# A change to a kernel

A Trainium2 kernel in Tile for eight cores. Each change is traced through the code before it is run; then its result is given, and at the end why.

## The reference

~~~python
import numpy as np
import jax
import jax.numpy as jnp
def _softmax(x, axis=-1):
    return jax.nn.softmax(x, axis=axis)
def _gelu(x):
    return jax.nn.gelu(x, approximate=True)
def _silu(x):
    return jax.nn.silu(x)
def _sigmoid(x):
    return jax.nn.sigmoid(x)
def _layernorm(x, axis=-1, eps=1e-5):
    m = jnp.mean(x, axis=axis, keepdims=True)
    v = jnp.var(x, axis=axis, keepdims=True)
    return (x - m) / jnp.sqrt(v + eps)
def _scatter_add(tgt, idx, src, axis=0):
    return tgt.at[idx].add(src)
def _segment_sum(src, seg, n):
    return jax.ops.segment_sum(src, seg, n)
kernel_name = 'mk_rec_standalone_d1_rec_724ae1'
def setup_float32(seed: int = 0):
    np.random.seed(seed)
    _w = jnp.asarray
    def _rec_inputs():
        import jax
        import jax.numpy as jnp
        _rk = jax.random.key(0)
        r_feature_emb = 7.22013e-05 + 1.00017 * jax.random.normal(jax.random.fold_in(_rk, 1), (4096, 32, 64), jnp.float32)
        return r_feature_emb
    r_feature_emb = _rec_inputs()
    def _L0_rec_setup():
        import jax, jax.numpy as jnp
        import numpy as np
        from itertools import combinations
        NUM_FIELDS = 32
        EMBED = 64
        PAIRS = np.array(list(combinations(range(NUM_FIELDS), 2)), dtype=np.int32)
        key = jax.random.key(0)
        k1, k2 = jax.random.split(key)
        feature_emb = jax.random.normal(k1, (4096, NUM_FIELDS, EMBED), dtype=jnp.float32)
        W = jax.random.normal(k2, (PAIRS.shape[0], EMBED, EMBED), dtype=jnp.float32) * (1.0 / np.sqrt(EMBED))
        return {'feature_emb': feature_emb, 'W': W}
    _L0_rec_all = _L0_rec_setup()
    _L0_rec_in = {k: v for k, v in _L0_rec_all.items() if k in ('W', )}
    del _L0_rec_all
    return {
        "r_feature_emb": r_feature_emb,
        "L0_rec_W": _L0_rec_in["W"],
    }
def reference_float32(r_feature_emb, L0_rec_W):
    import jax
    import jax.numpy as jnp
    def _L0_rec_ref(feature_emb, W):
        import jax, jax.numpy as jnp
        import numpy as np
        from itertools import combinations
        NUM_FIELDS = 32
        EMBED = 64
        PAIRS = np.array(list(combinations(range(NUM_FIELDS), 2)), dtype=np.int32)
        idx_i = jnp.asarray(PAIRS[:, 0])
        idx_j = jnp.asarray(PAIRS[:, 1])
        v_i = feature_emb[:, idx_i, :]
        v_j = feature_emb[:, idx_j, :]
        proj = jnp.einsum('bpe,pfe->bpf', v_i, W)
        return proj * v_j
    y = _L0_rec_ref(r_feature_emb, L0_rec_W)
    return y
_drawn_inputs = setup_float32
def setup_float32(seed=0):
    import zlib
    import numpy as np
    out = dict(_drawn_inputs(seed))
    spreads = {}
    factors = {}
    for name, (base, spread) in spreads.items():
        noise = np.random.default_rng([zlib.crc32(name.encode()), seed]).standard_normal(out[name].shape)
        drawn = base * np.exp(spread * noise) if base else spread * noise
        out[name] = jnp.asarray(drawn.astype(out[name].dtype))
    for name, factor in factors.items():
        out[name] = (out[name] * factor).astype(out[name].dtype)
    return out
def setup_inputs():
    return {k: jnp.asarray(v).astype(jnp.bfloat16) for k, v in setup_float32(0).items()}
def reference(**inputs):
    out = reference_float32(**{k: v.astype(jnp.float32) for k, v in inputs.items()})
    return jax.tree.map(lambda v: v.astype(jnp.bfloat16), out)
~~~

## The kernel

This version passes the check below.

~~~python
from concourse import mybir
from concourse.libnrt import PhysicalAddress, get_dma_mask_from_physical, logical_to_physical_core_id
from concourse.masks import make_identity
NF = 32
E = 64
NP = 496
CP = 32
NT = 4
NB = 4
GROUPS = [list(range(8))]
BF = mybir.dt.bfloat16
F32 = mybir.dt.float32
OFF = [i * (NF - 1) - i * (i - 1) // 2 for i in range(NF)]
def input_shard_spec():
    return {"r_feature_emb": (("core_a", "core_b", "hbm"), None, None)}
def segments(p0, p1):
    out = []
    for i in range(NF - 1):
        lo, hi = max(p0, OFF[i]), min(p1, OFF[i] + NF - 1 - i)
        if lo < hi:
            out.append((i, lo, hi, i + 1 + lo - OFF[i]))
    return out
def chip_cores(arm):
    me = arm.logical % 8
    return me, [logical_to_physical_core_id(arm.logical - me + r, arm.node_id_4) for r in range(8)]
def kernel(tc, ins, outs):
    nc = tc.nc
    x = ins["r_feature_emb"].rearrange("(t b) f e -> t b (f e)", b=128)
    w = ins["L0_rec_W"].rearrange("p f e -> (p f) e")
    out = outs[0].rearrange("(k t b) p f -> k t b (p f)", b=128, t=NT)
    pid = nc.partition_id()
    root = pid == 0
    POOL = mybir.EngineType.Pool
    chunks = [(p, min(p + CP, NP)) for p in range(0, NP, CP)]
    with (
        tc.sbuf_pool(name="const", bufs=1) as const,
        tc.sbuf_pool(name="wn", bufs=2) as wn_pool,
        tc.sbuf_pool(name="wt", bufs=2) as wt_pool,
        tc.sbuf_pool(name="stage", bufs=4) as st_pool,
        tc.sbuf_pool(name="slots", bufs=1) as sl_pool,
        tc.psum_pool(name="pt", bufs=2) as pt_pool,
        tc.psum_pool(name="pm", bufs=3) as pm_pool,
    ):
        ident = const.tile([128, 128], BF, name="ident")
        make_identity(nc, ident[:])
        xs = [const.tile([128, NF * E], BF, name=f"x{t}") for t in range(NT)]
        xts = [const.tile([E, NF, 128], BF, name=f"xt{t}") for t in range(NT)]
        slots = [[sl_pool.tile([128, CP * E], BF, name=f"slot{b}_{p}") for p in range(8)] for b in range(NB)]
        def load_w(c):
            p0, p1 = chunks[c]
            rows = (p1 - p0) * E
            n = rows // 128
            wn = wn_pool.tile([128, CP // 2, E], BF, name="wn")
            nc.scalar.dma_start(out=wn[:, :n, :], in_=w[p0 * E : p1 * E, :].rearrange("(q s) e -> q s e", q=128))
            wt = wt_pool.tile([E, CP * E], BF, name="wt")
            wv = wt[:, :rows].rearrange("e (q s) -> e q s", q=128)
            for g in range(0, n, 8):
                m = min(8, n - g)
                ps = pt_pool.tile([E, 8, 128], BF, name="ps")
                for s in range(m):
                    nc.tensor.transpose(ps[:, s, :], wn[:, g + s, :], ident[:])
                nc.vector.tensor_copy(wv[:, :, g : g + m], ps[:, :m, :].rearrange("e s q -> e q s"))
            return wt
        def load_x(t):
            nc.sync.dma_start(out=xs[t][:], in_=x[t])
            for g in range(0, NF, 8):
                ps = pt_pool.tile([E, 8, 128], BF, name="ps")
                for s in range(8):
                    nc.tensor.transpose(ps[:, s, :], xs[t][:, (g + s) * E : (g + s + 1) * E], ident[:])
                nc.scalar.copy(xts[t][:, g : g + 8, :], ps[:])
        rnd = 0
        for c, (p0, p1) in enumerate(chunks):
            wt = load_w(c)
            cols = (p1 - p0) * E
            for t in range(NT):
                if c == 0:
                    load_x(t)
                st = st_pool.tile([128, CP * E], BF, name="st")
                for h in range(p0, p1, 16):
                    pm = pm_pool.tile([128, 1024], F32, name="pm")
                    for b in range(h, h + 16, 8):
                        for i, lo, hi, j in segments(b, b + 8):
                            nc.tensor.matmul(
                                pm[:, (lo - h) * E : (hi - h) * E],
                                xts[t][:, i, :],
                                wt[:, (lo - p0) * E : (hi - p0) * E],
                                start=True,
                                stop=True,
                            )
                    for i, lo, hi, j in segments(h, h + 16):
                        nc.vector.tensor_mul(
                            st[:, (lo - p0) * E : (hi - p0) * E],
                            pm[:, (lo - h) * E : (hi - h) * E],
                            xs[t][:, j * E : (j + hi - lo) * E],
                        )
                sl = slots[rnd % NB]
                with tc.collective(replica_groups=GROUPS, shared_outs=[s[:] for s in sl[1:]], sems=2, alternate_barrier_sems=True, stream=rnd % NB) as cc:
                    for arm in tc.SwitchCoreId([POOL], n=128):
                        me, phys = chip_cores(arm)
                        if me:
                            to = PhysicalAddress.from_phys(phys[0], node_id=arm.node_id_4)
                            cc.remote_dma(
                                sl[me][:, :cols],
                                st[:, :cols],
                                remote_sem=cc.sems[me // 4],
                                pid=to.pnc,
                                routing_id=to.rid,
                                dma_engine_mask=get_dma_mask_from_physical(arm.pa.phys, phys[0]),
                            )
                        else:
                            cc.wait_entry_barrier(synchronizes=[])
                            for g in (range(1, 4), range(4, 8)):
                                n = sum(get_dma_mask_from_physical(phys[p], phys[0]).bit_count() for p in g)
                                cc.wait_inc(cc.sems[g[0] // 4], n, acquire=[sl[p][:] for p in g])
                nc.scalar.dma_start(out=out[0, t][:, p0 * E : p1 * E], in_=st[:, :cols], cond=root)
                for p in range(1, 8):
                    nc.sync.dma_start(out=out[p, t][:, p0 * E : p1 * E], in_=sl[p][:, :cols], cond=root)
                rnd += 1
~~~

## The check

Each version is built for the chip and then run in the instruction-level simulator with its race detector on. The run must end, and the outputs must be finite and agree with the reference within bounds. A version can fail by a data race, a semaphore race, a deadlock, NaN or inf, wrong values, a read of memory that it has not written, or a refusal by the build. The simulator fills memory that was never written with NaN and refuses most reads of bytes that still belong to an earlier tile. Tile gives a tile its slot at its first write; tiles of one tag take their slots in the order in which the code first writes them, while other ready work may be reordered; a deadlock over slots is found when the kernel is built. The race detector takes semaphore waits and drains, with what follows from them, as order. Queue order serves between TensorE's matmuls and transposes, except in the row-tile case below; on another engine it does not order a compute instruction's write after an earlier compute instruction's read, whatever the distance. It also counts as data races, when nothing orders them, two engines on one PSUM bank and 32-partition quadrant, reads included; two matmuls from different row tiles of one tiling mode into one bank and quadrant; and two Pool instructions in which different Q7 cores both read or both write the same 16 partitions, the cores being counted from each operand's start partition. A wait on an engine's compute instruction covers its earlier compute instructions. Most reads of SBUF or PSUM bytes last written under another tensor's name are refused, padding included.

## Change 1, to the kernel above

~~~diff
--- before.py
+++ after.py
@@ -5,11 +5,14 @@
 E = 64
 NP = 496
 CP = 32
+SUB = 8
 NT = 4
 NB = 4
+LAG = 2
 GROUPS = [list(range(8))]
 BF = mybir.dt.bfloat16
 F32 = mybir.dt.float32
+ENG = mybir.EngineType
 OFF = [i * (NF - 1) - i * (i - 1) // 2 for i in range(NF)]
 def input_shard_spec():
     return {"r_feature_emb": (("core_a", "core_b", "hbm"), None, None)}
@@ -28,91 +31,155 @@
     x = ins["r_feature_emb"].rearrange("(t b) f e -> t b (f e)", b=128)
     w = ins["L0_rec_W"].rearrange("p f e -> (p f) e")
     out = outs[0].rearrange("(k t b) p f -> k t b (p f)", b=128, t=NT)
-    pid = nc.partition_id()
-    root = pid == 0
-    POOL = mybir.EngineType.Pool
     chunks = [(p, min(p + CP, NP)) for p in range(0, NP, CP)]
     with (
         tc.sbuf_pool(name="const", bufs=1) as const,
-        tc.sbuf_pool(name="wn", bufs=2) as wn_pool,
+        tc.sbuf_pool(name="wn", bufs=3) as wn_pool,
         tc.sbuf_pool(name="wt", bufs=2) as wt_pool,
-        tc.sbuf_pool(name="stage", bufs=4) as st_pool,
+        tc.sbuf_pool(name="stage", bufs=5) as st_pool,
         tc.sbuf_pool(name="slots", bufs=1) as sl_pool,
         tc.psum_pool(name="pt", bufs=2) as pt_pool,
         tc.psum_pool(name="pm", bufs=3) as pm_pool,
+        tc.manual_schedule(engines={ENG.SP, ENG.PE, ENG.Activation, ENG.DVE}),
     ):
         ident = const.tile([128, 128], BF, name="ident")
         make_identity(nc, ident[:])
         xs = [const.tile([128, NF * E], BF, name=f"x{t}") for t in range(NT)]
         xts = [const.tile([E, NF, 128], BF, name=f"xt{t}") for t in range(NT)]
-        slots = [[sl_pool.tile([128, CP * E], BF, name=f"slot{b}_{p}") for p in range(8)] for b in range(NB)]
-        def load_w(c):
+        slots = [[None] + [sl_pool.tile([128, CP * E], BF, name=f"slot{b}_{p}") for p in range(1, 8)] for b in range(NB)]
+        wns = {}
+        def load_w(c, engine, **kw):
             p0, p1 = chunks[c]
-            rows = (p1 - p0) * E
-            n = rows // 128
-            wn = wn_pool.tile([128, CP // 2, E], BF, name="wn")
-            nc.scalar.dma_start(out=wn[:, :n, :], in_=w[p0 * E : p1 * E, :].rearrange("(q s) e -> q s e", q=128))
-            wt = wt_pool.tile([E, CP * E], BF, name="wt")
-            wv = wt[:, :rows].rearrange("e (q s) -> e q s", q=128)
-            for g in range(0, n, 8):
-                m = min(8, n - g)
+            n = (p1 - p0) // SUB
+            wn = wns[c] = wn_pool.tile([128, CP // SUB, 4, E], BF, name="wn")
+            src = w[p0 * E : p1 * E, :].rearrange("(u q s) e -> q u (s e)", q=128, s=4)
+            step = 1 if c == 0 else n
+            for u in range(0, n, step):
+                engine.dma_start(
+                    out=wn[:, u : u + step].rearrange("q u s e -> q u (s e)"), in_=src[:, u : u + step], **kw
+                )
+        nc.sync.dma_start(out=xs[0][:, : 16 * E], in_=x[0][:, : 16 * E])
+        load_w(0, nc.scalar)
+        nc.sync.dma_start(out=xs[0][:, 16 * E :], in_=x[0][:, 16 * E :])
+        for t in range(1, NT):
+            nc.sync.dma_start(out=xs[t][:], in_=x[t])
+        pid = nc.partition_id()
+        root = pid == 0
+        peer = pid != 0
+        def flip_w(c, wt, u, copy):
+            ps = pt_pool.tile([E, 8, 128], BF, name="ps")
+            for s in range(4):
+                nc.tensor.transpose(ps[:, s, :], wns[c][:, u, s, :], ident[:])
+            copy(
+                wt[:, u * 512 : (u + 1) * 512].rearrange("e (q s) -> e q s", s=4),
+                ps[:, :4, :].rearrange("e s q -> e q s"),
+            )
+        done = set()
+        def flip_x(c, t):
+            new = [i for i, *_ in segments(*chunks[c]) if (t, i) not in done]
+            done.update((t, i) for i in new)
+            for g in range(0, len(new), 8):
+                part = new[g : g + 8]
                 ps = pt_pool.tile([E, 8, 128], BF, name="ps")
-                for s in range(m):
-                    nc.tensor.transpose(ps[:, s, :], wn[:, g + s, :], ident[:])
-                nc.vector.tensor_copy(wv[:, :, g : g + m], ps[:, :m, :].rearrange("e s q -> e q s"))
-            return wt
-        def load_x(t):
-            nc.sync.dma_start(out=xs[t][:], in_=x[t])
-            for g in range(0, NF, 8):
-                ps = pt_pool.tile([E, 8, 128], BF, name="ps")
-                for s in range(8):
-                    nc.tensor.transpose(ps[:, s, :], xs[t][:, (g + s) * E : (g + s + 1) * E], ident[:])
-                nc.scalar.copy(xts[t][:, g : g + 8, :], ps[:])
-        rnd = 0
-        for c, (p0, p1) in enumerate(chunks):
-            wt = load_w(c)
+                for k, i in enumerate(part):
+                    nc.tensor.transpose(ps[:, k, :], xs[t][:, i * E : (i + 1) * E], ident[:])
+                nc.scalar.copy(xts[t][:, part[0] : part[0] + len(part), :], ps[:, : len(part), :])
+        def project(c, t, wt, pm, h, b):
+            p0, p1 = chunks[c]
+            for i, lo, hi, j in segments(b, b + SUB):
+                nc.tensor.matmul(
+                    pm[:, (lo - h) * E : (hi - h) * E],
+                    xts[t][:, i, :],
+                    wt[:, (lo - p0) * E : (hi - p0) * E],
+                    start=True,
+                    stop=True,
+                )
+        def scale(c, t, st, pm, h, a, b):
+            p0, p1 = chunks[c]
+            for i, lo, hi, j in segments(a, b):
+                nc.vector.tensor_mul(
+                    st[:, (lo - p0) * E : (hi - p0) * E],
+                    pm[:, (lo - h) * E : (hi - h) * E],
+                    xs[t][:, j * E : (j + hi - lo) * E],
+                )
+        def store(k, c, t, src, a, b):
+            p0, p1 = chunks[c]
+            nc.sync.dma_start(
+                out=out[k, t][:, a * E : b * E], in_=src[:, (a - p0) * E : (b - p0) * E], cond=root
+            )
+        def exchange(rnd, c, t, st):
+            p0, p1 = chunks[c]
             cols = (p1 - p0) * E
-            for t in range(NT):
-                if c == 0:
-                    load_x(t)
-                st = st_pool.tile([128, CP * E], BF, name="st")
-                for h in range(p0, p1, 16):
-                    pm = pm_pool.tile([128, 1024], F32, name="pm")
-                    for b in range(h, h + 16, 8):
-                        for i, lo, hi, j in segments(b, b + 8):
-                            nc.tensor.matmul(
-                                pm[:, (lo - h) * E : (hi - h) * E],
-                                xts[t][:, i, :],
-                                wt[:, (lo - p0) * E : (hi - p0) * E],
-                                start=True,
-                                stop=True,
+            sl = slots[rnd % NB]
+            lender = c % 7 + 1 if t == 1 and c + 1 < len(chunks) else None
+            lent = [wns[c + 1][:]] if lender else []
+            with tc.collective(
+                replica_groups=GROUPS,
+                shared_outs=[s[:] for s in sl[1:]] + lent,
+                sems=2,
+                alternate_barrier_sems=True,
+                stream=rnd % NB,
+            ) as cc:
+                for arm in tc.SwitchCoreId([ENG.Pool], n=128):
+                    me, phys = chip_cores(arm)
+                    if me:
+                        to = PhysicalAddress.from_phys(phys[0], node_id=arm.node_id_4)
+                        how = dict(
+                            remote_sem=cc.sems[me // 4],
+                            pid=to.pnc,
+                            routing_id=to.rid,
+                            dma_engine_mask=get_dma_mask_from_physical(arm.pa.phys, phys[0]),
+                        )
+                        if me == lender:
+                            cc.remote_dma(lent[0], lent[0], **how)
+                        cc.remote_dma(sl[me][:, :cols], st[:, :cols], **how)
+                    else:
+                        cc.wait_entry_barrier(synchronizes=[])
+                        for g in (range(1, 4), range(4, 8)):
+                            n = sum(
+                                get_dma_mask_from_physical(phys[p], phys[0]).bit_count() * (2 if p == lender else 1)
+                                for p in g
                             )
-                    for i, lo, hi, j in segments(h, h + 16):
-                        nc.vector.tensor_mul(
-                            st[:, (lo - p0) * E : (hi - p0) * E],
-                            pm[:, (lo - h) * E : (hi - h) * E],
-                            xs[t][:, j * E : (j + hi - lo) * E],
-                        )
-                sl = slots[rnd % NB]
-                with tc.collective(replica_groups=GROUPS, shared_outs=[s[:] for s in sl[1:]], sems=2, alternate_barrier_sems=True, stream=rnd % NB) as cc:
-                    for arm in tc.SwitchCoreId([POOL], n=128):
-                        me, phys = chip_cores(arm)
-                        if me:
-                            to = PhysicalAddress.from_phys(phys[0], node_id=arm.node_id_4)
-                            cc.remote_dma(
-                                sl[me][:, :cols],
-                                st[:, :cols],
-                                remote_sem=cc.sems[me // 4],
-                                pid=to.pnc,
-                                routing_id=to.rid,
-                                dma_engine_mask=get_dma_mask_from_physical(arm.pa.phys, phys[0]),
-                            )
-                        else:
-                            cc.wait_entry_barrier(synchronizes=[])
-                            for g in (range(1, 4), range(4, 8)):
-                                n = sum(get_dma_mask_from_physical(phys[p], phys[0]).bit_count() for p in g)
-                                cc.wait_inc(cc.sems[g[0] // 4], n, acquire=[sl[p][:] for p in g])
-                nc.scalar.dma_start(out=out[0, t][:, p0 * E : p1 * E], in_=st[:, :cols], cond=root)
-                for p in range(1, 8):
-                    nc.sync.dma_start(out=out[p, t][:, p0 * E : p1 * E], in_=sl[p][:, :cols], cond=root)
-                rnd += 1
+                            got = [sl[p][:] for p in g] + (lent if lender in g else [])
+                            cc.wait_inc(cc.sems[g[0] // 4], n, acquire=got)
+        def drain(rnd, c, t):
+            for p in range(1, 8):
+                store(p, c, t, slots[rnd % NB][p], *chunks[c])
+        rounds = [(c, t) for c in range(len(chunks)) for t in range(NT)]
+        wt = None
+        for rnd, (c, t) in enumerate(rounds):
+            p0, p1 = chunks[c]
+            n = (p1 - p0) // SUB
+            if t == 0:
+                wt = wt_pool.tile([E, CP * E], BF, name="wt")
+                if c:
+                    for u in range(n):
+                        flip_w(c, wt, u, nc.scalar.copy)
+            if t == 0 and c + 1 < len(chunks):
+                load_w(c + 1, nc.gpsimd, cond=peer)
+            flip_x(c, t)
+            st = st_pool.tile([128, CP * E], BF, name="st")
+            first = rnd == 0
+            if first:
+                flip_w(c, wt, 0, nc.vector.tensor_copy)
+            for h in range(p0, p1, 2 * SUB):
+                pm = pm_pool.tile([128, 2 * SUB * E], F32, name="pm")
+                for b in (h, h + SUB):
+                    if first and b + SUB < p1:
+                        flip_w(c, wt, (b + SUB - p0) // SUB, nc.scalar.copy)
+                    project(c, t, wt, pm, h, b)
+                    if first:
+                        scale(c, t, st, pm, h, b, b + SUB)
+                        if h == p0:
+                            store(0, c, t, st, b, b + SUB)
+                if not first:
+                    scale(c, t, st, pm, h, h, h + 2 * SUB)
+                if c == 0 and (rnd or h > p0):
+                    store(0, c, t, st, h, h + 2 * SUB)
+            if c:
+                store(0, c, t, st, p0, p1)
+            exchange(rnd, c, t, st)
+            if rnd >= LAG:
+                drain(rnd - LAG, *rounds[rnd - LAG])
+        for k in range(len(rounds) - LAG, len(rounds)):
+            drain(k, *rounds[k])
~~~

### Trace

1. The diff, hunk by hunk.
 - Constants: `SUB = 8`, `LAG = 2` and `ENG` are added.
 - Pools: wn goes from 2 to 3 bufs and stage from 4 to 5. `manual_schedule` fixes the written order on SP, PE, Activation and DVE, with Pool left out.
 - Slots: index 0 of each set becomes `None`, so 28 tiles instead of 32.
 - `load_w`: wn becomes [128, 4, 4, 64], with rows mapped "(u q s)". Chunk 0 loads on the scalar queue; later chunks load on gpsimd under `cond=peer`.
 - x loads move ahead of the rounds. `flip_w` and `flip_x` use the pt pool; `flip_x` flips only the new fields.
 - `project`, `scale`, `store` and `drain` split the former loop body; all stores sit on SP.
 - `exchange`: the collective gains a `lent` shared output, the next chunk's wn tile. One lender per chunk sends it to core 0, and core 0's wait count grows.

2. Space. Per partition: slots 28 x 4096 = 114688, stage 20480, wn 3 x 2048 = 6144, wt 8192, xs 16384, xts 4 x 8192 = 32768, ident 256. The sum is 198912 bytes against roughly 212992 usable, a margin of 14080. PSUM: pt is 2 x 1 bank (8 x 128 x 2 B = 2 KiB) and pm is 3 x 2 banks, eight in all. It fits exactly.

3. Is the new weight order right? Source row p0*64 + u*512 + q*4 + s lands at wn[q, u, s, :]. The transpose puts it at ps[e, s, q], and the copy writes wt column u*512 + q*4 + s. That column equals the row index, so `wt[:, (lo - p0) * E : (hi - p0) * E]` still selects pair lo. Each transpose writes 128 contiguous bf16 from an even start, so its pairs fill aligned words. Only `ps[:, :4, :]` is read, and those four were written.

4. Can a matmul read an xts field never flipped? For c=0, pairs 0..31 cover i=0 (0..30) and i=1 (31). `flip_x` flips fields 0 and 1. For c=1, pairs 32..63 touch i=1 and i=2, and only 2 is new. Chunk 15 covers pairs 480..495, whose late fields up to 30 are flipped when first needed. New fields are consecutive, so `part[0] : part[0] + len(part)` is a correct destination range. The j fields come from xs, loaded whole.

5. PSUM in the first round. For h=0, b=0 writes columns 0..511 of pm (one bank) and b=8 writes 512..1023 (the other). `scale(c, t, st, pm, h, b, b + SUB)` follows each. The DVE read of the first bank may overlap the PE write of the second, but the banks differ. Tile serialises pairs that share one. Every matmul has `start=True, stop=True` and sums nothing across instructions.

6. Are the own stores complete? Round 0 stores 0..8 and 8..16 inside the b loop, then h=16 by `rnd or h > p0`. Rounds 1 to 3 store each 16-pair half, and later chunks store p0..p1. Core 0's rows are covered once.

7. Do the fixed orders deadlock? Round r on SP issues its own stores and then drain(r-2). Drain(r-2) needs only exchange r-2, whose st came from earlier DVE work. Exchange r reuses slot set r % 4, last drained in round r-2 (drain of r-4), already ahead of it on SP. The st tile of round r+5 needs store r and exchange r, neither of which needs a later round. Chunk c+1's wn takes the slot of chunk c-2, whose flips were issued two chunks before. At t=0 of chunk c+1, PE waits for wn[c+1], which on core 0 arrives in exchange (c, t=1), two rounds earlier. No cycle appears in the printed lines.

8. Who writes wn on core 0? `load_w(c + 1, nc.gpsimd, cond=peer)` moves nothing there. The writer is `cc.remote_dma(lent[0], lent[0], **how)` from the lender. Core 0 waits with `n` doubled for the lender, and `acquire=got` includes `lent` in the lender's group. For c=0 the lender is 1, in range(1, 4), on `cc.sems[0]`. The lender's two transfers each increment by the mask's bit count, which the factor 2 matches. Only the complete sum is waited for, so an early fill from one transfer does not let the wait pass. The doubt about the semaphore is answered by that sum.

9. Is every byte sent by the lender written? `lent = [wns[c + 1][:]]` names the whole tile, all four u units, while `load_w` writes only `n = (p1 - p0) // SUB` units. First trip, c=0: chunk 1 is 32..64, n=4, one DMA writes wn[:, 0:4]. Middle trip, c=7: chunk 8 is 256..288, n=4, full. Last trip, c=14: chunk 15 is 480..496, n=2. There `step = n = 2`, so one DMA writes wn[:, 0:2], 1024 of 2048 bytes per partition.

10. At c=14, t=1, round 57, `c + 1 < len(chunks)` is 15 < 16, so there is a lender: 14 % 7 + 1 = 1. Core 1 then sends `wns[15][:]`, including units 2 and 3. No printed line writes those units under that tile. The three wn slots rotate by first write, so chunk 15 takes the slot of chunks 0, 3, 6, 9 and 12. Units 2 and 3 still hold chunk 12's weights there. The transfer therefore reads bytes that belong to an earlier tile, and the simulator refuses that. By contrast the st transfer is cut to `:cols`. The received half would never be used (`for u in range(n)` flips two units), so values would not be hurt; the read itself is the fault. Could `shared_outs` count as a write on core 1? It is a declaration; data reaches core 0 only. How the builder marks it is not printed, which leaves some doubt.

11. Remaining places. Drains of chunk 15 read `sl[p]` columns 0..1023, exactly the columns sent. The tail loop drains rounds 62 and 63 once each. Remote writes next to crossbar transposes do not arise, since transposes here run on TensorE.

12. Weighing: layout, PSUM, counts and slot order hold on the printed lines. The one fault is the whole-tile lend of the half-filled chunk 15 in round 57, met on every schedule. The forecast is a refused read of another tile's leftover bytes.

Verdict before the run: it reads memory that it has not written, or goes out of bounds (chance of passing: 10 in 100).

### Result

The version read memory that it had not written, or went out of bounds.

~~~text
concourse.bass_interp.WorkerFailure: Worker process crashed during simulation: 2 (exit code 1)
Worker 2 raised RuntimeError: Attempt to read data for sbuf tensor wn_11243 (id: 129) accessed memory that's potentially conflicting with
- wn_8854 (line 54, id: 111)
~~~

## Trying a fix

Steps 9 and 10 found this fault: the read `wn_11243` (id 129) fits chunk 15's half-filled tile, and `wn_8854` (line 54, id 111) the slot's earlier tile, chunk 12's. The reader is likely core 1's lend; worker 2 is then not its logical number. Sending only loaded units cures it.

~~~diff
--- before.py
+++ after.py
@@ -114,4 +114,5 @@
             lender = c % 7 + 1 if t == 1 and c + 1 < len(chunks) else None
             lent = [wns[c + 1][:]] if lender else []
+            units = (chunks[c + 1][1] - chunks[c + 1][0]) // SUB if lender else 0
             with tc.collective(
                 replica_groups=GROUPS,
@@ -132,5 +133,5 @@
                         )
                         if me == lender:
-                            cc.remote_dma(lent[0], lent[0], **how)
+                            cc.remote_dma(wns[c + 1][:, :units], wns[c + 1][:, :units], **how)
                         cc.remote_dma(sl[me][:, :cols], st[:, :cols], **how)
                     else:
~~~

The lend of chunk 15 now reads units 0 and 1, which its load wrote, and core 0 flips only those two. All other lends keep four units. The mask, the number of transfers and thus the doubled count stay, and no space is added. The declared output stays the whole tile, as the slots do beside `:cols`. The remaining risk is a race or an ordering fault in the last rounds that the stop hid. Chance of passing: 84 in 100.

The patched version passed the check.

The run confirms that sending `wns[c + 1][:, :units]` ends the refusal and that no second fault stood behind it in the check; the patched version was not run on a chip. The patch cures the fault for the check: the stale half is no longer read or sent. It adds no ordering and gives up no part of the change. The whole tile is still declared and acquired, as each slot is beside its `:cols` transfer. The run does not show which core worker 2 is.

## Why change 1 failed

The deciding rule comes from the check: most reads of bytes last written under another tensor's name are refused, even where nobody uses the value. Before the change no weight tile was sent, and the transposes read only `wn[:, g + s, :]` below n, the part that had been loaded. By the code a chip run of the failing version is unharmed (not run): `for u in range(n)` never flips the stale units.

On a chip. Only the checker objects to this; by the code and the pages no harm to the result on a chip follows (not run).

The trace in hindsight. Steps 9 and 10 decided it, and they hold on the point that matters: the lend was wider than the load. Step 7 is false in "two rounds earlier": exchange (c, t=1) is round 4c+1 and chunk c+1 starts at round 4c+4, three rounds later; its finding on deadlock does not depend on it. Step 10's doubt whether `shared_outs` counts as a write on the lender is settled by the two runs, which differ only in that send: the read was refused, and the patched version, which still declares the whole tile, passed once the send was narrowed. Step 10 names core 1, the message worker 2, and nothing printed maps one to the other.

To carry over. When a change sends or copies a whole rotating tile whose loader fills only part of it for a short last chunk, compare the bytes read with the bytes written for that chunk, and see which earlier tile held the slot.
